# Moving the final threshold count of batches 2 and 3 from VectorE to a fifth ScalarE Sign round, with the semaphore counts renumbered

A Trainium2 kernel in raw Bass, reviewed for correctness before it was run.

## The reference

~~~python
import numpy as np
import jax
import jax.numpy as jnp
def _softmax(x, axis=-1):
    return jax.nn.softmax(x, axis=axis)
def _gelu(x):
    return jax.nn.gelu(x, approximate=True)
def _silu(x):
    return jax.nn.silu(x)
def _sigmoid(x):
    return jax.nn.sigmoid(x)
def _layernorm(x, axis=-1, eps=1e-05):
    m = jnp.mean(x, axis=axis, keepdims=True)
    v = jnp.var(x, axis=axis, keepdims=True)
    return (x - m) / jnp.sqrt(v + eps)
def _scatter_add(tgt, idx, src, axis=0):
    return tgt.at[idx].add(src)
def _segment_sum(src, seg, n):
    return jax.ops.segment_sum(src, seg, n)
kernel_name = 'mk_xattn_ffn_d1_seqx_r4_c53b2c'
def setup_inputs(seed: int=0):
    np.random.seed(seed)
    _w = jnp.asarray
    def _rec_inputs():
        import jax
        import jax.numpy as jnp
        _rk = jax.random.key(seed)
        x = 0.5 + 0.2887 * jax.random.normal(jax.random.fold_in(_rk, 1), (4, 512, 512), jnp.float32)
        _lenS = 512 - jax.random.randint(jax.random.fold_in(_rk, 7), (4,), 0, max(1, 512 // 4) + 1, jnp.int32)
        _lenS2 = 512 - jax.random.randint(jax.random.fold_in(_rk, 8), (4,), 0, max(1, 512 // 4) + 1, jnp.int32)
        _ctx_512P = jax.random.normal(jax.random.fold_in(_rk, 11), (4, 16, 128), jnp.float32)
        _ctx_512c = jax.random.dirichlet(jax.random.fold_in(_rk, 511), 0.3 * jnp.ones((16,), jnp.float32), (4, 512))
        _ctx_512t = jnp.einsum('bsk,bkd->bsd', _ctx_512c, _ctx_512P)
        _ctx_512t = _ctx_512t * jax.lax.rsqrt(jnp.mean(jnp.square(_ctx_512t)) + 1e-12) * 0.953939
        ctx_512 = -0.000392918 + 0.999932 * (_ctx_512t + 0.3 * jax.random.normal(jax.random.fold_in(_rk, 611), (4, 512, 128), jnp.float32))
        return (x, ctx_512)
    x, ctx_512 = _rec_inputs()
    def _L0_xattn_setup():
        import jax, jax.numpy as jnp
        import numpy as np
        B, N, D = (16, 512, 128)
        H = 4
        TOP_K_RATIO = 0.3
        key = jax.random.key(seed)
        k1, k2, k3, k4 = jax.random.split(key, 4)
        h = jax.random.normal(k1, (B, N, D), dtype=jnp.float32)
        adj_raw = jax.random.uniform(k2, (B, N, N), dtype=jnp.float32)
        lim = 1.0 / np.sqrt(D)
        Wq = jax.random.uniform(k3, (D, D), minval=-lim, maxval=lim, dtype=jnp.float32)
        Wk = jax.random.uniform(k4, (D, D), minval=-lim, maxval=lim, dtype=jnp.float32)
        gamma_raw = jnp.float32(-0.85)
        return {'h': h, 'adj_raw': adj_raw, 'Wq': Wq, 'Wk': Wk, 'gamma_raw': gamma_raw}
    _L0_xattn_all = _L0_xattn_setup()
    _L0_xattn_in = {k: v for k, v in _L0_xattn_all.items() if k in ('Wq', 'Wk', 'gamma_raw')}
    del _L0_xattn_all
    def _L0_ffn_setup():
        import jax, jax.numpy as jnp
        import numpy as np
        EPS = 1e-05
        RMS_EPS = 1e-06
        def _rmsnorm(x):
            return x * jax.lax.rsqrt(jnp.mean(x * x, axis=-1, keepdims=True) + RMS_EPS)
        def _act_quant(x):
            scale = 127.0 / jnp.clip(jnp.max(jnp.abs(x), axis=-1, keepdims=True), EPS)
            q = jnp.round(jnp.clip(x * scale, -128.0, 127.0)) / scale
            return x + jax.lax.stop_gradient(q - x)
        def _weight_quant(w):
            scale = 1.0 / jnp.clip(jnp.mean(jnp.abs(w)), EPS)
            q = jnp.round(jnp.clip(w * scale, -1.0, 1.0)) / scale
            return w + jax.lax.stop_gradient(q - w)
        def _bitlinear(x, w):
            xq = _act_quant(_rmsnorm(x))
            wq = _weight_quant(w)
            return jnp.einsum('bsi,oi->bso', xq, wq)
        key = jax.random.key(seed)
        k1, k2, k3, k4 = jax.random.split(key, 4)
        B, S, D, F = (2, 512, 512, 2048)
        x = jax.random.normal(k1, (B, S, D), dtype=jnp.float32)
        w_gate = jax.random.normal(k2, (F, D), dtype=jnp.float32) * 0.02
        w_up = jax.random.normal(k3, (F, D), dtype=jnp.float32) * 0.02
        w_down = jax.random.normal(k4, (D, F), dtype=jnp.float32) * 0.02
        return {'x': x, 'w_gate': w_gate, 'w_up': w_up, 'w_down': w_down}
    _L0_ffn_all = _L0_ffn_setup()
    _L0_ffn_in = {k: v for k, v in _L0_ffn_all.items() if k in ('w_gate', 'w_up', 'w_down')}
    del _L0_ffn_all
    return {'x': x, 'ctx_512': ctx_512, 'L0_xattn_Wq': _L0_xattn_in['Wq'], 'L0_xattn_Wk': _L0_xattn_in['Wk'], 'L0_xattn_gamma_raw': _L0_xattn_in['gamma_raw'], 'L0_ffn_w_gate': _L0_ffn_in['w_gate'], 'L0_ffn_w_up': _L0_ffn_in['w_up'], 'L0_ffn_w_down': _L0_ffn_in['w_down']}
def reference(x, ctx_512, L0_xattn_Wq, L0_xattn_Wk, L0_xattn_gamma_raw, L0_ffn_w_gate, L0_ffn_w_up, L0_ffn_w_down):
    import jax
    import jax.numpy as jnp
    def _L0_xattn_ref(h, adj_raw, Wq, Wk, gamma_raw):
        import jax, jax.numpy as jnp
        import numpy as np
        B, N, D = (16, 512, 128)
        H = 4
        TOP_K_RATIO = 0.3
        b, n, dm = h.shape
        d = dm // H
        Q = (h @ Wq.T).reshape(b, n, H, d).transpose(0, 2, 1, 3)
        K = (h @ Wk.T).reshape(b, n, H, d).transpose(0, 2, 1, 3)
        sim = jnp.einsum('bhnd,bhmd->bnm', Q, K) / (jnp.sqrt(jnp.float32(d)) * H)
        k = max(1, int(n * TOP_K_RATIO))
        topk_vals = jax.lax.top_k(sim, k)[0]
        threshold = topk_vals[:, :, -1:]
        sparse_mask = (sim >= threshold).astype(sim.dtype)
        A_learned = jax.nn.sigmoid(sim) * sparse_mask
        A_learned = (A_learned + jnp.swapaxes(A_learned, -1, -2)) * 0.5
        gamma = jax.nn.sigmoid(gamma_raw)
        return (1.0 - gamma) * adj_raw + gamma * A_learned
    def _L0_ffn_ref(x, w_gate, w_up, w_down):
        import jax, jax.numpy as jnp
        import numpy as np
        EPS = 1e-05
        RMS_EPS = 1e-06
        def _rmsnorm(x):
            return x * jax.lax.rsqrt(jnp.mean(x * x, axis=-1, keepdims=True) + RMS_EPS)
        def _act_quant(x):
            scale = 127.0 / jnp.clip(jnp.max(jnp.abs(x), axis=-1, keepdims=True), EPS)
            q = jnp.round(jnp.clip(x * scale, -128.0, 127.0)) / scale
            return x + jax.lax.stop_gradient(q - x)
        def _weight_quant(w):
            scale = 1.0 / jnp.clip(jnp.mean(jnp.abs(w)), EPS)
            q = jnp.round(jnp.clip(w * scale, -1.0, 1.0)) / scale
            return w + jax.lax.stop_gradient(q - w)
        def _bitlinear(x, w):
            xq = _act_quant(_rmsnorm(x))
            wq = _weight_quant(w)
            return jnp.einsum('bsi,oi->bso', xq, wq)
        gate = jax.nn.silu(_bitlinear(x, w_gate))
        up = _bitlinear(x, w_up)
        return _bitlinear(gate * up, w_down)
    x = x + _L0_xattn_ref(ctx_512, _layernorm(x, axis=-1), L0_xattn_Wq, L0_xattn_Wk, L0_xattn_gamma_raw)
    x = x + _L0_ffn_ref(_layernorm(x, axis=-1), L0_ffn_w_gate, L0_ffn_w_up, L0_ffn_w_down)
    return x
_drawn_inputs = setup_inputs
def setup_inputs(seed=0):
    import zlib
    import numpy as np
    out = dict(_drawn_inputs(seed))
    spreads = {}
    factors = {}
    for name, (base, spread) in spreads.items():
        noise = np.random.default_rng([zlib.crc32(name.encode()), seed]).standard_normal(out[name].shape)
        drawn = base * np.exp(spread * noise) if base else spread * noise
        out[name] = jnp.asarray(drawn.astype(out[name].dtype))
    for name, factor in factors.items():
        out[name] = (out[name] * factor).astype(out[name].dtype)
    return out
~~~

## The kernel before

This version passed the check below.

Parts that the change does not touch are left out, as marked.

~~~python
from contextlib import ExitStack
import concourse.bass as bass
from concourse import mybir
P = 128
F32 = mybir.dt.float32
BF16 = mybir.dt.bfloat16
I32 = mybir.dt.int32
I16 = mybir.dt.int16
I8 = mybir.dt.int8
ALU = mybir.AluOpType
ACT = mybir.ActivationFunctionType
AX = mybir.AxisListType
BIG = 3.0e38
HEADS, TOP_K_RATIO = 4, 0.3
LN_EPS, RMS_EPS, Q_EPS = 1e-5, 1e-6, 1e-5
def build(nc, x, ctx_h, Wq, Wk, gamma_raw, w_gate, w_up, w_down, out):
    B, N, D = x.shape
    DM = ctx_h.shape[2]
    F = w_gate.shape[0]
    NT = N // P
    KD = D // P
    KF = F // P
    HF = F // 2
    TILES = B * NT
    GROUP = 2048
    K_TOP = max(1, int(N * TOP_K_RATIO))
    SIM_SCALE = 1.0 / (float(DM // HEADS) ** 0.5 * HEADS)
    AIM = K_TOP - 4.5
    START_Z = 0.525
    STEPS = (1 / 170, 1 / 250, 1 / 250, 1 / 500)
    ROUNDS = 4
    BISECTIONS = 300
    WARM = 11
    assert NT == 4 and DM == P and F == 2048 and N == D == 512
    with ExitStack() as stack:
        def sb(name, shape, dt=F32):
            return stack.enter_context(nc.sbuf_tensor(name, shape, dt))
        def ps(name, shape, dt=F32):
            return stack.enter_context(nc.psum_tensor(name, shape, dt))
        def sem(name):
            return stack.enter_context(nc.semaphore(name))
        X = sb("X", [P, B, NT, D])
        C = sb("C", [P, B, NT, DM])
        WgT = sb("WgT", [P, F // P, KD, P], BF16)
        WuT = sb("WuT", [P, F // P, KD, P], BF16)
        WdT = sb("WdT", [P, KF, D], BF16)
        identf = sb("identf", [P, P])
        onesf = sb("onesf", [P, P])
        wqk = sb("wqk", [P, 2, DM])
        M = sb("M", [P, DM])
        place = sb("place", [P, 8])
        halfc = sb("halfc", [P, 2])
        gam = sb("gam", [P, 8])
        wsum = sb("wsum", [P, 3, 4])
        wm = sb("wm", [P, 3])
        ws = sb("ws", [P, 3])
        S0 = sb("S0", [P, 4 * GROUP])
        S1 = sb("S1", [P, 4 * GROUP])
        STAGE = [S0, S1, S0]
        QUANT = [WdT[:, :, :].rearrange("p k d -> p (k d)").rearrange("p (g s f) -> p g s f", g=4, s=2)]
        QUANT += [s_[:, :].bitcast(BF16).rearrange("p (g s f) -> p g s f", g=4, s=2)[:, :, :, 0:GROUP // 2]
                  for s_ in STAGE[1:]]
        h = S1[:, 0:2 * F].rearrange("p (a f) -> p a f", a=2)
        S1b = S1[:, 2 * F:4 * F].bitcast(BF16)
        hq = S1b[:, 0:2 * F].rearrange("p (a f) -> p a f", a=2)
        hqT = S1b[:, 2 * F:4 * F].rearrange("p (a k m) -> p a k m", a=2, k=KF)
        sg = sb("sg", [P, 2, HF])
        junk_h = sb("junk_h", [P, F], I8)
        junk_c = sb("junk_c", [P, NT, N], I8)
        junk_x = sb("junk_x", [P, 2, N], I8)
        junk_w = [d_[:, :, :, :].rearrange("p a k d -> p (a k d)").rearrange("p (g f) -> p g f", g=4)
# ... lines 72 to 74 left out
        GT = sb("GT", [P, N])
        ROWS = [sb(f"rows{k}", [P, NT, N]) for k in range(2)]
        SIG = sb("sig", [P, NT, N])
        mask = sb("mask", [P, N])
        qx = sb("qx", [P, NT, D], BF16)
        xqT = sb("xqT", [P, NT, KD, P], BF16)
        bnx = sb("bnx", [P, NT, 6])
        mvx = sb("mvx", [P, NT, 2])
        bns = sb("bns", [P, NT, 6])
        mvs = sb("mvs", [P, NT, 2])
        lnc = sb("lnc", [P, 4, NT])
        srch = sb("srch", [P, 8, NT])
        sd, nthr, thr_t, cs, c_fin, off, thr, ptmp = (srch[:, k, :] for k in range(8))
        m8 = sb("m8", [P, NT, 8])
        pick = sb("pick", [P, NT, 8])
        miss = sb("miss", [P, NT])
        flag = sb("flag", [P, 2])
        brk = sb("brk", [P, 7, NT])
        xs = sb("xs", [P, 9, NT])
        sumx, ssx, amx, var_x, rr, m_x, dx, amf, qsx = (xs[:, k, :] for k in range(9))
        gsc = sb("gsc", [P, 2, NT])
        usc = sb("usc", [P, 2, NT])
        su2 = sb("su2", [P, 2, NT])
        sud = sb("sud", [P, 2, NT])
        hfl = sb("hfl", [P, 2, NT])
        ssh = sb("ssh", [P, 4])
        amh = sb("amh", [P, 4])
        amc = sb("amc", [P, 4])
        aml = sb("aml", [P, 1])
        qh = sb("qh", [P, 4])
        dh = sb("dh", [P, 4])
        hsc = sb("hsc", [P, 6])
        G = ps("G", [P, HF])
        U = ps("U", [P, HF])
        DN = ps("DN", [P, 512])
        AT = ps("AT", [P, 512])
        SIM = ps("SIM", [P, 512])
        TR = ps("TR", [P, 512])
        def at_bank(a, j):
            return (TR, AT, SIM, TR if a else DN)[j]
        def down_bank(i):
            return (DN, AT, SIM, TR)[i % NT] if i >= TILES - NT else DN
        def sim_bank(a, j):
            if a == 0:
                return (SIM[:, :], TR[:, :], U[:, 0:512], U[:, 512:1024])[j]
            if a == 1:
                return (G[:, 0:512], G[:, 512:1024], U[:, 0:512], U[:, 512:1024])[j]
            return SIM[:, :]
        s_small = sem("s_small")
        s_ctx = sem("s_ctx")
        s_ctx2 = [sem(f"s_ctx2_{k}") for k in range(2)]
        s_xin = [sem(f"s_xin{k}") for k in range(B)]
        s_win = [[sem(f"s_win{w}_{g}") for g in range(4)] for w in range(3)]
        s_const = sem("s_const")
        s_wabs_act = sem("s_wabs_act")
        s_wabs_dve = sem("s_wabs_dve")
        s_wtot = sem("s_wtot")
        s_wscale = sem("s_wscale")
        s_wi = sem("s_wi")
        s_wq = sem("s_wq")
        s_wt = [[sem(f"s_wt{w}_{g}") for g in range(4)] for w in range(3)]
        s_warm = sem("s_warm")
        s_m = sem("s_m")
        s_msb = sem("s_msb")
        s_gam = sem("s_gam")
        s_gamc = sem("s_gamc")
        ctxT_psum = sem("ctxT_psum")
        hT_ready = sem("hT_ready")
        gt_psum = sem("gt_psum")
        GT_ready = sem("GT_ready")
        sim_psum = sem("sim_psum")
        sim_ready = sem("sim_ready")
        tanh_ready = sem("tanh_ready")
        sig_ready = sem("sig_ready")
        xstat = sem("xstat")
        simstat = sem("simstat")
        thr_act = sem("thr_act")
        thr_dve = sem("thr_dve")
        cnt_act = sem("cnt_act")
        miss_ready = sem("miss_ready")
        flag_psum = sem("flag_psum")
        a_ready = sem("a_ready")
# ... lines 157 to 181 left out
        ABS_ACT = ((1,), (0, 1, 2, 3), (0, 1, 2, 3))
        n_act = [sum(len(ABS_ACT[v]) for v in range(w + 1)) for w in range(3)]
        n_dve = [4 * (w + 1) - n_act[w] for w in range(3)]
        W_ORDER = [(0, 1, 2, 3), (0, 1, 2, 3), (0, 1, 2, 3)]
        block = stack.enter_context(nc.Block())
        def w_turn(w, g):
            return 4 * w + W_ORDER[w].index(g)
        @block.sync
        def _(sp):
# ... lines 191 to 194 left out
            def w_load(w, src, g):
                if w < 2:
                    sp.dma_start(STAGE[w][:, g * GROUP:(g + 1) * GROUP].rearrange("p (c d) -> p c d", d=D),
                                 src[g * 512:(g + 1) * 512, :].rearrange("(c p) d -> p c d", p=P)
                                 ).then_inc(s_win[w][g], 16)
                else:
                    sp.wait_ge(s_wq, w_turn(0, g) + 1)
                    sp.dma_start(S0[:, g * GROUP:(g + 1) * GROUP], src[g * P:(g + 1) * P, :]).then_inc(s_win[2][g], 16)
# ... lines 203 to 206 left out
            def w_transpose(w, g):
                sp.wait_ge(s_wq, w_turn(w, g) + 1)
                if w == 0:
                    sp.dma_start_transpose(WgT[:, 4 * g:4 * g + 4].rearrange("p c k m -> p (c k) m"),
                                           QUANT[0][:, g].rearrange("p s f -> p (s f)")).then_inc(s_wt[0][g], 16)
                    return
                for s in range(2):
                    if w == 1:
                        o = WuT[:, 4 * g + 2 * s:4 * g + 2 * s + 2].rearrange("p c k m -> p (c k) m")
                    else:
                        o = WdT[:, 8 * s:8 * s + 8, g * P:(g + 1) * P]
                    sp.dma_start_transpose(o, QUANT[w][:, g, s, :]).then_inc(s_wt[w][g], 16)
# ... lines 219 to 253 left out
        def _(pe):
# ... lines 255 to 277 left out
            def a_transposes(a, *js):
                pe.wait_ge(a_ready, NT * a + NT)
                for j in js:
                    if j == 1 and a + 1 < B:
                        pe.wait_ge(GT_ready, a + 2)
                    if j == 0:
                        pe.wait_ge(x1_ready, NT * a) if a else pe.wait_ge(sim_ready, 2)
                    if j == 1 and a:
                        pe.wait_ge(x1_ready, NT * a - 2)
                    if j == 2:
                        pe.wait_ge(sim_ready, NT * min(a + 2, B) if a else 1)
                    if j == 3:
                        pe.wait_ge(x1_ready, NT * a + 1) if a else pe.wait_ge(s_wscale, 2)
                    for s in range(NT):
                        last = nc.tensor.transpose(at_bank(a, j)[:, s * P:(s + 1) * P], SIG[:, s, j * P:(j + 1) * P],
                                                   identf[:, :])
                    last.then_inc(aT_psum, 1)
            def miss_total(a):
                pe.wait_ge(miss_ready, a + 1)
                pe.wait_ge(GT_ready, min(a + 2, B))
                if a:
                    pe.wait_ge(x1_ready, NT * a - 2)
                nc.tensor.matmul(AT[:, 0:NT], onesf[:, :], miss[:, :], start=True, stop=True).then_inc(flag_psum, 1)
            def warm(n, w):
                pe.wait_ge(qx_ready, 1) if w else pe.wait_ge(xc_ready, 1)
                pe.wait_ge(sim_ready, 2 * NT)
                for k in range(n):
                    nc.tensor.matmul(U[:, 0:P], onesf[:, :], onesf[:, :], start=True, stop=True)
            def gate(u):
# ... lines 307 to 310 left out
                if i == 0:
                    pe.wait_ge(s_wt[0][2 * hs], 16)
                    pe.wait_ge(s_wt[0][2 * hs + 1], 16)
                pe.wait_ge(silu_done, u) if u else pe.wait_ge(sim_ready, NT + 2)
                for c in range(2):
                    n = 2 * hs + c
# ... lines 317 to 320 left out
            def up(u):
                i, hs = divmod(u, 2)
                t = i % NT
                pe.wait_ge(mul_done, u) if u else pe.wait_ge(sim_ready, 2 * NT)
                if i == 0:
                    pe.wait_ge(s_wt[1][2 * hs], 32)
# ... lines 327 to 333 left out
            def down(i, hs):
# ... lines 335 to 338 left out
                if hs == 0:
# ... lines 340 to 343 left out
                    elif i <= TILES - NT:
                        pe.wait_ge(final_done, i)
                    else:
                        pe.wait_ge(x1_ready, NT * B)
                for k in range(hs * KF // 2, (hs + 1) * KF // 2):
# ... lines 349 to 376 left out
            gate(11); up(11); a_transposes(2, 2); down(2, 0); gate(12); a_transposes(2, 3); down(2, 1); gate(13)
            up(12); down(3, 0); down(3, 1); up(13); gate(14); up(14); down(4, 0); down(4, 1); gate(15); up(15)
            gate(16); up(16); down(5, 0); gate(17); down(5, 1); up(17); gate(18); down(6, 0); miss_total(3)
            down(6, 1); up(18); gate(19); up(19); gate(20); up(20); down(7, 0); a_transposes(3, 0)
            a_transposes(3, 1); a_transposes(3, 2); gate(21); up(21); a_transposes(3, 3); down(7, 1); gate(22)
            up(22); gate(23); up(23); down(8, 0); gate(24); up(24); gate(25); down(8, 1); gate(26); up(25)
            gate(27); up(26); down(9, 0); down(9, 1); up(27); gate(28); up(28); down(10, 0); down(10, 1); gate(29)
            up(29); gate(30); up(30); down(11, 0); down(11, 1); gate(31); down(12, 0); down(12, 1); up(31)
            down(13, 0); down(13, 1); down(14, 0); down(14, 1); down(15, 0); down(15, 1)
        @block.scalar
        def _(act):
            A = nc.scalar.activation
            def evac_hT(a):
                act.wait_ge(ctxT_psum, a + 1)
                if a:
                    act.wait_ge(sim_psum, NT * a)
                A(hT[:, :], AT[:, :], ACT.Copy).then_inc(hT_ready, 1)
            def evac_GT(a):
                act.wait_ge(gt_psum, a + 1)
                A(GT[:, :], AT[:, :], ACT.Copy).then_inc(GT_ready, 1)
            def sims(a, *js):
                for j in js:
                    act.wait_ge(sim_psum, NT * a + j + 1)
                    if a >= 2 and j == 0:
                        act.wait_ge(xi_ready, NT * (a - 1))
                    A(ROWS[a % 2][:, j, :], sim_bank(a, j), ACT.Copy).then_inc(sim_ready, 1)
            def tanhs(a, *js):
                for j in js:
                    act.wait_ge(sim_ready, NT * a + j + 1)
                    if a and j == 0:
                        act.wait_ge(aT_psum, NT * a)
                        act.wait_ge(w_ready, NT * a)
                    A(SIG[:, j, :], ROWS[a % 2][:, j, :], ACT.Tanh, scale=0.5).then_inc(tanh_ready, 1)
            def counts(a, r, p):
                act.wait_ge(thr_act, 2 * (ROUNDS * a + r) + p + 1)
                if a and r == 0:
                    act.wait_ge(cnt_act, NT * ROUNDS * a)
                for j in (2 * p, 2 * p + 1):
                    A(junk_c[:, j, :], ROWS[a % 2][:, j, :], ACT.Sign, bias=nthr[:, j:j + 1],
                      accum_out=cs[:, j:j + 1]).then_inc(cnt_act, 1)
            def centre(a, *js):
                for j in js:
                    act.wait_ge(x1_ready, NT * a + j + 1)
                    A(ROWS[a % 2][:, j, :], X[:, a, j, :], ACT.Identity, bias=sumx[:, j:j + 1],
                      scale=-float(D)).then_inc(xc_ready, 1)
            def x_squares(a, *js):
                for j in js:
                    act.wait_ge(x1_ready, NT * a + j + 1)
                    if NT * a + j >= 2:
                        act.wait_ge(ssx_ready, NT * a + j - 1)
                    A(junk_x[:, j % 2, :], X[:, a, j, :], ACT.Square, bias=sumx[:, j:j + 1], scale=-float(D),
                      accum_out=ssx[:, j:j + 1]).then_inc(ssx_ready, 1)
            def silu(u):
                i, hs = divmod(u, 2)
                b, t = divmod(i, NT)
                if u % (2 * NT) == 0:
                    act.wait_ge(xcoef, b + 1)
                act.wait_ge(g_psum, u + 1)
                if u >= 2:
                    act.wait_ge(mul_done, u - 1)
                A(sg[:, u % 2, :], G[:, :], ACT.Silu, scale=gsc[:, b % 2, t:t + 1]).then_inc(silu_done, 1)
            def squares(i):
                act.wait_ge(mul_done, 2 * i + 2)
                if i:
                    act.wait_ge(ssh_ready, i)
                if i >= 4:
                    act.wait_ge(hcoef, i - 3)
                A(junk_h[:, :], h[:, i % 2, :], ACT.Square, accum_out=ssh[:, i % 4:i % 4 + 1]).then_inc(ssh_ready, 1)
            def w_abs(w, *groups):
                for g in groups:
                    act.wait_ge(s_win[w][g], 16)
                    if w:
                        act.wait_ge(s_wabs_act, n_act[w - 1])
                    if w == 2:
                        act.wait_ge(s_wt[0][g], 16)
                    A(junk_w[w][:, g, :], STAGE[w][:, g * GROUP:(g + 1) * GROUP], ACT.Abs,
                      accum_out=wsum[:, w, g:g + 1]).then_inc(s_wabs_act, 1)
            def w_round(w, *groups):
                for g in groups:
                    act.wait_ge(s_wscale, w + 1)
                    A(QUANT[w][:, g].bitcast(I16),
                      STAGE[w][:, g * GROUP:(g + 1) * GROUP].rearrange("p (s f) -> p s f", s=2),
                      ACT.Copy, scale=ws[:, w:w + 1]).then_inc(s_wi, 1)
            act.wait_ge(s_small, 48)
            A(gam[:, 1:2], gam[:, 0:1], ACT.Tanh, scale=0.5).then_inc(s_gam, 1)
            act.wait_ge(s_m, 1)
            A(M[:, :], DN[:, 0:DM], ACT.Copy, scale=SIM_SCALE).then_inc(s_msb, 1)
            evac_hT(0); evac_GT(0); sims(0, 0); sims(0, 1); sims(0, 2); sims(0, 3); w_abs(0, 1); counts(0, 0, 0)
            counts(0, 0, 1); counts(0, 1, 0); counts(0, 1, 1); counts(0, 2, 0); counts(0, 2, 1); evac_hT(1)
            counts(0, 3, 0); counts(0, 3, 1); evac_GT(1); tanhs(0, 0); tanhs(0, 1); tanhs(0, 2); tanhs(0, 3)
            w_abs(1, 0); w_abs(1, 1); w_abs(1, 2); w_abs(1, 3); sims(1, 0); sims(1, 1); sims(1, 2); sims(1, 3)
            counts(1, 0, 0); w_round(1, 0); counts(1, 0, 1); counts(1, 1, 0); w_round(1, 1); counts(1, 1, 1)
            counts(1, 2, 0); centre(0, 0); x_squares(0, 0); centre(0, 1); x_squares(0, 1); centre(0, 2)
            counts(1, 2, 1); counts(1, 3, 0); evac_hT(2); counts(1, 3, 1); x_squares(0, 2); centre(0, 3)
            evac_GT(2); tanhs(1, 0); w_abs(2, 3); w_round(1, 2); w_abs(2, 0); w_abs(2, 1); x_squares(0, 3)
            w_abs(2, 2); w_round(1, 3); sims(2, 0); silu(0); tanhs(1, 1); tanhs(1, 2); tanhs(1, 3); sims(2, 1)
            silu(1); sims(2, 2); w_round(2, 0); sims(2, 3); w_round(2, 1); w_round(2, 2); counts(2, 0, 0)
            counts(2, 0, 1); silu(2); counts(2, 1, 0); counts(2, 1, 1); silu(3); counts(2, 2, 0); w_round(2, 3)
            squares(0); silu(4); centre(1, 0); centre(1, 1); x_squares(1, 0); x_squares(1, 1); counts(2, 2, 1)
            centre(1, 2); centre(1, 3); silu(5); counts(2, 3, 0); counts(2, 3, 1); silu(6); evac_hT(3)
            x_squares(1, 2); x_squares(1, 3); squares(1); tanhs(2, 0); tanhs(2, 1); silu(7); tanhs(2, 2)
            evac_GT(3); squares(2); tanhs(2, 3); sims(3, 0); sims(3, 1); silu(8); silu(9); squares(3); sims(3, 2)
            squares(4); silu(10); sims(3, 3); centre(2, 0); centre(2, 1); silu(11); counts(3, 0, 0)
            counts(3, 0, 1); counts(3, 1, 0); silu(12); counts(3, 1, 1); counts(3, 2, 0); counts(3, 2, 1)
            x_squares(2, 0); silu(13); x_squares(2, 1); centre(2, 2); centre(2, 3); counts(3, 3, 0)
            counts(3, 3, 1); squares(5); squares(6); silu(14); tanhs(3, 0); tanhs(3, 1); x_squares(2, 2)
            x_squares(2, 3); silu(15); silu(16); squares(7); silu(17); tanhs(3, 2); silu(18); squares(8)
            tanhs(3, 3); silu(19); squares(9); silu(20); silu(21); centre(3, 0); centre(3, 1); x_squares(3, 0)
            x_squares(3, 1); centre(3, 2); centre(3, 3); x_squares(3, 2); silu(22); x_squares(3, 3); silu(23)
            squares(10); silu(24); silu(25); silu(26); silu(27); squares(11); squares(12); squares(13); silu(28)
            silu(29); silu(30); silu(31); squares(14); squares(15)
        @block.vector
        def _(dve):
            V = nc.vector
            def sim_stats(a, *js):
                for j in js:
                    dve.wait_ge(sim_ready, NT * a + j + 1)
                    V.bn_stats(bns[:, j, :], ROWS[a % 2][:, j, 0:N // 2])
                dve.drain()
                for j in js:
                    last = V.bn_aggr(mvs[:, j, :], bns[:, j, :])
                last.then_inc(simstat, 1)
            def x_stats(a, *js):
                if js[0] == 0:
                    dve.wait_ge(s_xin[a], 16)
                for j in js:
                    V.bn_stats(bnx[:, j, :], X[:, a, j, :])
                dve.drain()
                for j in js:
                    last = V.bn_aggr(mvx[:, j, :], bnx[:, j, :])
                last.then_inc(xstat, 1)
            def rank(a, j):
                if j % 2 == 0:
                    dve.wait_ge(thr_dve, 2 * a + j // 2 + 1)
                V.tensor_scalar(mask[:, :], ROWS[a % 2][:, j, :], thr_t[:, j:j + 1], None, ALU.is_ge, ALU.add,
                                accum_out=c_fin[:, j:j + 1])
                dve.drain()
                V.scalar_tensor_tensor(mask[:, :], mask[:, :], -BIG, ROWS[a % 2][:, j, :], ALU.mult, ALU.add)
                dve.drain()
                V.max(m8[:, j, :], mask[:, :])
                dve.drain()
            def note_misses(a):
                V.tensor_scalar(off, c_fin, AIM, None, ALU.subtract)
                dve.drain()
                V.tensor_tensor(miss[:, :], off, off, ALU.mult)
                dve.drain()
                V.tensor_scalar(miss[:, :], miss[:, :], 16.0, None, ALU.is_gt).then_inc(miss_ready, 1)
            def threshold(a):
                for j in range(NT):
                    V.scalar_tensor_tensor(pick[:, j, :], place[:, :], off[:, j:j + 1], m8[:, j, :],
                                           ALU.is_equal, ALU.mult)
                dve.drain()
                V.tensor_reduce(thr, pick[:, :, :], AX.X, ALU.add)
                dve.drain()
            def masked(a, *js):
                for j in js:
                    dve.wait_ge(sig_ready, NT * a + j + 1)
                    V.scalar_tensor_tensor(SIG[:, j, :], ROWS[a % 2][:, j, :], thr[:, j:j + 1], SIG[:, j, :],
                                           ALU.is_ge, ALU.mult).then_inc(a_ready, 1)
            def x1(a, *js):
                for j in js:
                    dve.wait_ge(w_ready, NT * a + j + 1)
                    dve.wait_ge(aT_psum, NT * a + j + 1)
                    V.scalar_tensor_tensor(X[:, a, j, :], at_bank(a, j)[:, :], 1.0, X[:, a, j, :], ALU.mult, ALU.add,
                                           accum_out=sumx[:, j:j + 1]).then_inc(x1_ready, 1)
            def x_absmax(a, *js):
                for j in js:
                    dve.wait_ge(xc_ready, NT * a + j + 1)
                    V.tensor_reduce(amx[:, j:j + 1], ROWS[a % 2][:, j, :], AX.X, ALU.max, apply_absolute_value=True)
            def x_scale(a, *js):
                c = slice(js[0], js[-1] + 1)
                dve.drain()
                V.tensor_scalar(amf[:, c], amx[:, c], D * Q_EPS * (LN_EPS * RMS_EPS) ** 0.5, 1.0 / 127.0,
                                ALU.max, ALU.mult)
                dve.drain()
                V.reciprocal(qsx[:, c], amf[:, c]).then_inc(qsx_ready, len(js))
            def x_cast(a, *js):
# ... lines 554 to 556 left out
            def general_path(a):
                dve.wait_ge(flag_psum, a + 1)
                V.tensor_reduce(flag[0:1, 0:1], AT[0:1, 0:NT], AX.X, ALU.add)
                dve.drain()
                missed = dve.value_load(flag[0:1, 0:1].bitcast(I32))
                lo, hi, mid, c, up, dl, dr = (brk[:, k, :] for k in range(7))
                rows = ROWS[a % 2]
                with dve.If(missed != 0):
                    V.tensor_reduce(lo, rows[:, :, :], AX.X, ALU.min)
                    V.tensor_reduce(hi, rows[:, :, :], AX.X, ALU.max)
                    V.tensor_reduce(dl, rows[:, :, :], AX.X, ALU.max, apply_absolute_value=True)
                    dve.drain()
                    V.tensor_scalar(dl, dl, 1e-6, 1e-37, ALU.mult, ALU.add)
                    dve.drain()
                    V.tensor_tensor(hi, dl, hi, ALU.add)
                    dve.drain()
                    with dve.Fori(0, BISECTIONS):
                        V.tensor_scalar(dl, lo, 0.5, None, ALU.mult)
                        dve.drain()
                        V.scalar_tensor_tensor(mid, hi, 0.5, dl, ALU.mult, ALU.add)
                        dve.drain()
                        for j in range(NT):
                            V.tensor_scalar(mask[:, :], rows[:, j, :], mid[:, j:j + 1], None, ALU.is_ge, ALU.add,
                                            accum_out=c[:, j:j + 1])
                            dve.drain()
# ... lines 582 to 587 left out
                    for j in range(NT):
                        V.tensor_scalar(mask[:, :], rows[:, j, :], hi[:, j:j + 1], None, ALU.is_ge, ALU.add,
                                        accum_out=c_fin[:, j:j + 1])
                        dve.drain()
                        V.scalar_tensor_tensor(mask[:, :], mask[:, :], -BIG, rows[:, j, :], ALU.mult, ALU.add)
                        dve.drain()
                        V.max(m8[:, j, :], mask[:, :])
                        dve.drain()
                    V.tensor_scalar(off, c_fin, float(K_TOP - 8), float(K_TOP - 1), ALU.max, ALU.min)
                    dve.drain()
                    V.tensor_scalar(off, off, AIM, None, ALU.subtract)
                    dve.drain()
            def mul(u):
# ... lines 601 to 608 left out
            def h_absmax(i):
                dve.wait_ge(mul_done, 2 * i + 2)
                V.tensor_reduce(amh[:, i % 4:i % 4 + 1], h[:, i % 2, :], AX.X, ALU.max, apply_absolute_value=True)
            def last_absmax(hs):
                i = TILES - 1
                dve.wait_ge(mul_done, 2 * i + hs + 1)
                V.tensor_reduce(amh[:, i % 4:i % 4 + 1] if hs == 0 else aml[:, 0:1],
                                h[:, i % 2, hs * HF:(hs + 1) * HF], AX.X, ALU.max, apply_absolute_value=True)
            def last_scale():
                i, c = TILES - 1, slice((TILES - 1) % 4, (TILES - 1) % 4 + 1)
                dve.wait_ge(hcoef, i - 3)
                dve.drain()
                V.scalar_tensor_tensor(amh[:, c], amh[:, c], aml[:, 0:1], hfl[:, (B - 1) % 2, NT - 1:NT],
                                       ALU.max, ALU.max)
                dve.drain()
                V.tensor_scalar(amc[:, c], amh[:, c], 1.0 / 127.0, None, ALU.mult)
# ... lines 625 to 638 left out
            def h_scale(i):
# ... lines 640 to 644 left out
                dve.drain()
                V.tensor_scalar(amc[:, c], amh[:, c], hfl[:, b % 2, t:t + 1], 1.0 / 127.0, ALU.max, ALU.mult)
                dve.drain()
                V.reciprocal(qh[:, c], amc[:, c]).then_inc(qh_ready, 1)
# ... lines 649 to 651 left out
            def final(i):
# ... lines 653 to 655 left out
                V.scalar_tensor_tensor(X[:, b, t, :], down_bank(i)[:, :], dh[:, i % 4:i % 4 + 1], X[:, b, t, :],
                                       ALU.mult, ALU.add).then_inc(final_done, 1)
            def w_scale(w):
                dve.wait_ge(s_wtot, w + 1)
                V.tensor_reduce(wm[:, w:w + 1], DN[:, 0:4], AX.X, ALU.add)
                dve.drain()
                V.tensor_scalar(wm[:, w:w + 1], wm[:, w:w + 1], 1.0 / (F * D), Q_EPS, ALU.mult, ALU.max)
                dve.drain()
                V.reciprocal(ws[:, w:w + 1], wm[:, w:w + 1]).then_inc(s_wscale, 1)
            def w_abs(w, *groups):
                for g in groups:
                    dve.wait_ge(s_win[w][g], 16)
                    V.tensor_reduce(wsum[:, w, g:g + 1], STAGE[w][:, g * GROUP:(g + 1) * GROUP], AX.X, ALU.add,
                                    apply_absolute_value=True).then_inc(s_wabs_dve, 1)
            def w_quant(w, *groups):
                for g in groups:
# ... lines 672 to 675 left out
                    if w == 0:
# ... lines 677 to 679 left out
                        dve.drain()
                    else:
                        dve.wait_ge(s_wi, n - 3)
                    V.tensor_scalar(q, q.bitcast(I16), 1.0, -1.0, ALU.min, ALU.max).then_inc(s_wq, 1)
            w_abs(0, 0); sim_stats(0, 0, 1); sim_stats(0, 2, 3); x_stats(0, 0, 1); x_stats(0, 2, 3); w_abs(0, 2)
            w_abs(0, 3); w_scale(0); w_quant(0, 0); w_quant(0, 1); w_quant(0, 2); rank(0, 0); rank(0, 1)
# ... lines 686 to 708 left out
            x_absmax(3, 2); x_absmax(3, 3); x_scale(3, 0, 1, 2, 3); mul(22); final(7); x_cast(3, 0, 1); mul(23)
            h_absmax(10); h_cast(9); h_scale(10); h_absmax(11); x_cast(3, 2, 3); mul(24); h_scale(11); mul(25)
            h_cast(10); final(8); h_absmax(12); mul(26); h_floor(3); h_scale(12); final(9); mul(27); h_cast(11)
            mul(28); h_absmax(13); h_cast(12); h_scale(13); final(10); mul(29); mul(30); h_absmax(14); final(11)
            h_scale(14); h_cast(13); h_cast(14); last_absmax(0); mul(31); last_absmax(1); last_scale()
            last_round(0); last_round(1); final(12); final(13); final(14); final(15)
        @block.gpsimd
        def _(pool):
            G_ = nc.gpsimd
            rsq, root = (halfc[:, k:k + 1] for k in range(2))
            def bc(col, n):
                return col.to_broadcast([P, n])
            G_.memset(onesf[:, :], 1.0).then_inc(s_const, 1)
            G_.memset(identf[:, :], 0.0)
            for k, v in enumerate((-0.5, 0.5)):
                G_.memset(halfc[:, k:k + 1], v)
            for k in range(8):
                G_.memset(place[:, k:k + 1], 3.5 - k)
            pool.drain()
            G_.affine_select(out=identf[:, :], in_=identf[:, :], compare_op=ALU.not_equal, fill=1.0,
                             base=0, pattern=[[-1, P]], channel_multiplier=1).then_inc(s_const, 4)
            pool.wait_ge(s_gam, 1)
            G_.tensor_scalar(gam[:, 2:3], gam[:, 1:2], 0.125, 0.125, ALU.mult, ALU.add)
            G_.tensor_scalar(gam[:, 3:4], gam[:, 1:2], -0.5, 0.5, ALU.mult, ALU.add)
            G_.tensor_scalar(gam[:, 4:5], gam[:, 1:2], 0.5, -0.5, ALU.mult, ALU.add)
            pool.drain()
            def sigmoids(a, *js):
                for j in js:
                    pool.wait_ge(tanh_ready, NT * a + j + 1)
                    G_.tensor_scalar(SIG[:, j, :], SIG[:, j, :], gam[:, 2:3], gam[:, 2:3],
                                     ALU.mult, ALU.add).then_inc(sig_ready, 1)
            def first_threshold(a, p):
                js = slice(2 * p, 2 * p + 2)
                pool.wait_ge(simstat, 2 * a + p + 1)
                G_.tensor_tensor(sd[:, js], mvs[:, js, 1], bc(root, 2), ALU.pow)
                pool.drain()
                G_.tensor_scalar(ptmp[:, js], sd[:, js], -START_Z, 0.0, ALU.mult, ALU.add)
                pool.drain()
                G_.tensor_tensor(nthr[:, js], ptmp[:, js], mvs[:, js, 0], ALU.subtract).then_inc(thr_act, 1)
            def update(a, r, p):
                js = slice(2 * p, 2 * p + 2)
                pool.wait_ge(cnt_act, NT * (ROUNDS * a + r) + 2 * p + 2)
                g = STEPS[r] / 2
                G_.tensor_scalar(ptmp[:, js], cs[:, js], N - 2 * AIM, g, ALU.add, ALU.mult)
                pool.drain()
                G_.tensor_tensor(ptmp[:, js], ptmp[:, js], sd[:, js], ALU.mult)
                pool.drain()
                last = G_.tensor_tensor(nthr[:, js], nthr[:, js], ptmp[:, js], ALU.subtract)
                if r < ROUNDS - 1:
                    last.then_inc(thr_act, 1)
                else:
                    pool.drain()
                    G_.tensor_scalar(thr_t[:, js], nthr[:, js], -1.0, 0.0, ALU.mult, ALU.add).then_inc(thr_dve, 1)
            def ln_coef(a):
                pool.wait_ge(xstat, 2 * a + 2)
                G_.tensor_scalar(lnc[:, 3, :], mvx[:, :, 1], LN_EPS, 1.0, ALU.add, ALU.mult)
                pool.drain()
                G_.tensor_tensor(lnc[:, 0, :], lnc[:, 3, :], bc(rsq, NT), ALU.pow)
                pool.drain()
                G_.tensor_scalar(lnc[:, 1, :], lnc[:, 0, :], gam[:, 3:4], 1.0, ALU.mult, ALU.add)
                G_.tensor_scalar(lnc[:, 3, :], lnc[:, 0, :], gam[:, 4:5], 0.0, ALU.mult, ALU.add)
                pool.drain()
                G_.tensor_tensor(lnc[:, 2, :], lnc[:, 3, :], mvx[:, :, 0], ALU.mult)
                pool.drain()
            def lnx(a, *js):
                for j in js:
                    G_.tensor_scalar(X[:, a, j, :], X[:, a, j, :], lnc[:, 1, j:j + 1], lnc[:, 2, j:j + 1],
                                     ALU.mult, ALU.add)
            def add_a(a, *js):
                pool.drain()
                for j in js:
                    pool.wait_ge(a_ready, NT * a + j + 1)
                    G_.tensor_tensor(X[:, a, j, :], X[:, a, j, :], SIG[:, j, :], ALU.add).then_inc(w_ready, 1)
            def x_coef(a):
                pool.wait_ge(ssx_ready, NT * a + NT)
                G_.tensor_scalar(var_x, ssx, (1.0 + RMS_EPS) / float(D) ** 3, LN_EPS * RMS_EPS, ALU.mult, ALU.add)
                pool.drain()
                G_.tensor_tensor(rr, var_x, bc(rsq, NT), ALU.pow)
                pool.drain()
                pool.wait_ge(qsx_ready, NT * a + NT)
                G_.tensor_tensor(m_x, rr, amx, ALU.mult)
                pool.drain()
                G_.tensor_scalar(dx, m_x, D * Q_EPS, 1.0 / (127.0 * D), ALU.max, ALU.mult)
                pool.drain()
                pool.wait_ge(s_wscale, 2)
# ... lines 794 to 799 left out
            def x_round(a, *js):
                for j in js:
                    pool.wait_ge(qsx_ready, NT * a + j + 1)
                    if a:
                        pool.wait_ge(xqT_ready[j], 16 * a)
                    G_.tensor_scalar(qx[:, j, :].bitcast(I16), ROWS[a % 2][:, j, :], qsx[:, j:j + 1], -1.0,
                                     ALU.mult, ALU.mult).then_inc(xi_ready, 1)
            def d_coef(b):
# ... lines 808 to 811 left out
            def h_coef(i, n):
# ... lines 813 to 817 left out
                pool.drain()
                G_.tensor_scalar(v, v, F * RMS_EPS, 1.0, ALU.add, ALU.mult)
                pool.wait_ge(qh_ready, i + n)
                G_.tensor_tensor(m, amc[:, c], sud[:, b % 2, ts], ALU.mult)
# ... lines 822 to 855 left out
_INS = ["x", "ctx_512", "L0_xattn_Wq", "L0_xattn_Wk", "L0_xattn_gamma_raw", "L0_ffn_w_gate", "L0_ffn_w_up",
        "L0_ffn_w_down"]
def kernel(**inputs):
    import numpy as _np
    import concourse.bacc as _bacc
    from concourse import mybir as _mybir
    from concourse.bass_utils import run_bass_kernel_spmd as _run
    nc = _bacc.Bacc("TRN2", target_bir_lowering=False, num_devices=1)
    arrays, args = {}, []
    for name in _INS:
# ... lines 866 to 869 left out
        args.append(nc.dram_tensor(f"in_{name}", a.shape, _mybir.dt.from_np(a.dtype), kind="ExternalInput").ap())
    shape = arrays["in_x"].shape
    args.append(nc.dram_tensor("out_0", shape, _mybir.dt.float32, kind="ExternalOutput").ap())
    build(nc, *args)
    r = _run(nc, [arrays], core_ids=[0])
    return r.results[0]["out_0"]
~~~

## The change

For the batches in `ACT_LAST`, the pass on VectorE that compares each row with its final threshold and counts the hits is replaced by one more Sign activation on ScalarE. That activation writes its signs as uint8, so the rows above the threshold become a ready 0/1 mask, and its accumulator gives the count. VectorE then only applies the mask and takes the top eight, and `note_misses` derives `off` from `cs` and also flags a value equal to the threshold. `rounds_to(a)` renumbers `thr_act` and `cnt_act` for the batches that have five rounds.

~~~diff
--- before.py
+++ after.py
@@ -6,8 +6,9 @@
 BF16 = mybir.dt.bfloat16
 I32 = mybir.dt.int32
 I16 = mybir.dt.int16
 I8 = mybir.dt.int8
+U8 = mybir.dt.uint8
 ALU = mybir.AluOpType
 ACT = mybir.ActivationFunctionType
 AX = mybir.AxisListType
 BIG = 3.0e38
@@ -28,8 +29,9 @@
     AIM = K_TOP - 4.5
     START_Z = 0.525
     STEPS = (1 / 170, 1 / 250, 1 / 250, 1 / 500)
     ROUNDS = 4
+    ACT_LAST = (2, 3)
     BISECTIONS = 300
     WARM = 11
     assert NT == 4 and DM == P and F == 2048 and N == D == 512
     with ExitStack() as stack:
@@ -111,8 +113,10 @@
         SIM = ps("SIM", [P, 512])
         TR = ps("TR", [P, 512])
         def at_bank(a, j):
             return (TR, AT, SIM, TR if a else DN)[j]
+        def rounds_to(a):
+            return ROUNDS * a + sum(k < a for k in ACT_LAST)
         def down_bank(i):
             return (DN, AT, SIM, TR)[i % NT] if i >= TILES - NT else DN
         def sim_bank(a, j):
             if a == 0:
@@ -407,13 +411,15 @@
                         act.wait_ge(aT_psum, NT * a)
                         act.wait_ge(w_ready, NT * a)
                     A(SIG[:, j, :], ROWS[a % 2][:, j, :], ACT.Tanh, scale=0.5).then_inc(tanh_ready, 1)
             def counts(a, r, p):
-                act.wait_ge(thr_act, 2 * (ROUNDS * a + r) + p + 1)
+                act.wait_ge(thr_act, 2 * (rounds_to(a) + r) + p + 1)
                 if a and r == 0:
-                    act.wait_ge(cnt_act, NT * ROUNDS * a)
+                    act.wait_ge(cnt_act, NT * rounds_to(a))
+                    if a - 1 in ACT_LAST:
+                        act.wait_ge(miss_ready, a)
                 for j in (2 * p, 2 * p + 1):
-                    A(junk_c[:, j, :], ROWS[a % 2][:, j, :], ACT.Sign, bias=nthr[:, j:j + 1],
+                    A(junk_c[:, j, :].bitcast(U8) if r == ROUNDS else junk_c[:, j, :], ROWS[a % 2][:, j, :], ACT.Sign, bias=nthr[:, j:j + 1],
                       accum_out=cs[:, j:j + 1]).then_inc(cnt_act, 1)
             def centre(a, *js):
                 for j in js:
                     act.wait_ge(x1_ready, NT * a + j + 1)
@@ -472,15 +478,15 @@
             w_abs(2, 2); w_round(1, 3); sims(2, 0); silu(0); tanhs(1, 1); tanhs(1, 2); tanhs(1, 3); sims(2, 1)
             silu(1); sims(2, 2); w_round(2, 0); sims(2, 3); w_round(2, 1); w_round(2, 2); counts(2, 0, 0)
             counts(2, 0, 1); silu(2); counts(2, 1, 0); counts(2, 1, 1); silu(3); counts(2, 2, 0); w_round(2, 3)
             squares(0); silu(4); centre(1, 0); centre(1, 1); x_squares(1, 0); x_squares(1, 1); counts(2, 2, 1)
-            centre(1, 2); centre(1, 3); silu(5); counts(2, 3, 0); counts(2, 3, 1); silu(6); evac_hT(3)
+            centre(1, 2); centre(1, 3); silu(5); counts(2, 3, 0); counts(2, 4, 0); counts(2, 3, 1); counts(2, 4, 1); silu(6); evac_hT(3)
             x_squares(1, 2); x_squares(1, 3); squares(1); tanhs(2, 0); tanhs(2, 1); silu(7); tanhs(2, 2)
             evac_GT(3); squares(2); tanhs(2, 3); sims(3, 0); sims(3, 1); silu(8); silu(9); squares(3); sims(3, 2)
             squares(4); silu(10); sims(3, 3); centre(2, 0); centre(2, 1); silu(11); counts(3, 0, 0)
             counts(3, 0, 1); counts(3, 1, 0); silu(12); counts(3, 1, 1); counts(3, 2, 0); counts(3, 2, 1)
-            x_squares(2, 0); silu(13); x_squares(2, 1); centre(2, 2); centre(2, 3); counts(3, 3, 0)
-            counts(3, 3, 1); squares(5); squares(6); silu(14); tanhs(3, 0); tanhs(3, 1); x_squares(2, 2)
+            x_squares(2, 0); silu(13); x_squares(2, 1); centre(2, 2); centre(2, 3); counts(3, 3, 0); counts(3, 4, 0)
+            counts(3, 3, 1); counts(3, 4, 1); squares(5); squares(6); silu(14); tanhs(3, 0); tanhs(3, 1); x_squares(2, 2)
             x_squares(2, 3); silu(15); silu(16); squares(7); silu(17); tanhs(3, 2); silu(18); squares(8)
             tanhs(3, 3); silu(19); squares(9); silu(20); silu(21); centre(3, 0); centre(3, 1); x_squares(3, 0)
             x_squares(3, 1); centre(3, 2); centre(3, 3); x_squares(3, 2); silu(22); x_squares(3, 3); silu(23)
             squares(10); silu(24); silu(25); silu(26); silu(27); squares(11); squares(12); squares(13); silu(28)
@@ -504,9 +510,19 @@
                 dve.drain()
                 for j in js:
                     last = V.bn_aggr(mvx[:, j, :], bnx[:, j, :])
                 last.then_inc(xstat, 1)
+            def rank_signs(a, j):
+                dve.wait_ge(cnt_act, NT * (rounds_to(a) + ROUNDS) + j + 1)
+                V.scalar_tensor_tensor(mask[:, :], junk_c[:, j, :].bitcast(U8), -BIG, ROWS[a % 2][:, j, :],
+                                       ALU.mult, ALU.add)
+                dve.drain()
+                V.max(m8[:, j, :], mask[:, :])
+                dve.drain()
             def rank(a, j):
+                if a in ACT_LAST:
+                    rank_signs(a, j)
+                    return
                 if j % 2 == 0:
                     dve.wait_ge(thr_dve, 2 * a + j // 2 + 1)
                 V.tensor_scalar(mask[:, :], ROWS[a % 2][:, j, :], thr_t[:, j:j + 1], None, ALU.is_ge, ALU.add,
                                 accum_out=c_fin[:, j:j + 1])
@@ -515,8 +531,17 @@
                 dve.drain()
                 V.max(m8[:, j, :], mask[:, :])
                 dve.drain()
             def note_misses(a):
+                if a in ACT_LAST:
+                    V.tensor_scalar(off, cs, 0.5, N / 2 - AIM, ALU.mult, ALU.add)
+                    V.scalar_tensor_tensor(c_fin, m8[:, :, 0], -1.0, nthr, ALU.mult, ALU.is_equal)
+                    dve.drain()
+                    V.tensor_tensor(miss[:, :], off, off, ALU.mult)
+                    dve.drain()
+                    V.scalar_tensor_tensor(miss[:, :], miss[:, :], 16.0, c_fin, ALU.is_gt,
+                                           ALU.max).then_inc(miss_ready, 1)
+                    return
                 V.tensor_scalar(off, c_fin, AIM, None, ALU.subtract)
                 dve.drain()
                 V.tensor_tensor(miss[:, :], off, off, ALU.mult)
                 dve.drain()
@@ -739,23 +764,25 @@
                                      ALU.mult, ALU.add).then_inc(sig_ready, 1)
             def first_threshold(a, p):
                 js = slice(2 * p, 2 * p + 2)
                 pool.wait_ge(simstat, 2 * a + p + 1)
+                if a - 1 in ACT_LAST:
+                    pool.wait_ge(miss_ready, a)
                 G_.tensor_tensor(sd[:, js], mvs[:, js, 1], bc(root, 2), ALU.pow)
                 pool.drain()
                 G_.tensor_scalar(ptmp[:, js], sd[:, js], -START_Z, 0.0, ALU.mult, ALU.add)
                 pool.drain()
                 G_.tensor_tensor(nthr[:, js], ptmp[:, js], mvs[:, js, 0], ALU.subtract).then_inc(thr_act, 1)
             def update(a, r, p):
                 js = slice(2 * p, 2 * p + 2)
-                pool.wait_ge(cnt_act, NT * (ROUNDS * a + r) + 2 * p + 2)
+                pool.wait_ge(cnt_act, NT * (rounds_to(a) + r) + 2 * p + 2)
                 g = STEPS[r] / 2
                 G_.tensor_scalar(ptmp[:, js], cs[:, js], N - 2 * AIM, g, ALU.add, ALU.mult)
                 pool.drain()
                 G_.tensor_tensor(ptmp[:, js], ptmp[:, js], sd[:, js], ALU.mult)
                 pool.drain()
                 last = G_.tensor_tensor(nthr[:, js], nthr[:, js], ptmp[:, js], ALU.subtract)
-                if r < ROUNDS - 1:
+                if r < ROUNDS - 1 or a in ACT_LAST:
                     last.then_inc(thr_act, 1)
                 else:
                     pool.drain()
                     G_.tensor_scalar(thr_t[:, js], nthr[:, js], -1.0, 0.0, ALU.mult, ALU.add).then_inc(thr_dve, 1)
~~~

## The check

The check is the build for the chip, then a run in the instruction-level simulator with its race detector on. The run must end, and the outputs must be finite and agree with the reference within bounds. The ways it can end:

A. it passes
B. a data race: two accesses to the same memory (SBUF, PSUM or DRAM) that nothing orders, a PSUM bank conflict among them
C. a semaphore race: a wait that different increments can meet, or an increment or clear that is not ordered with a wait and can change what the wait sees
D. deadlock or hang: instructions wait on each other for ever, whether the build finds the cycle, the simulator stops, or the run times out
E. NaN or inf turns up in an output or on the way
F. wrong values: finite, but they differ from the reference by more than the check allows
G. a read of memory that was never written or still holds another tile's data, or an access out of bounds
H. the build refuses the kernel: no space, an operand or instruction that the hardware rules do not allow, or a check of the builder such as low-precision accumulation
I. the chip stops the program with an error

## The review, before the run

**`thr_act` totals.** `rounds_to` gives 0, 4, 8, 13 for batches 0 to 3. A batch in `ACT_LAST` raises `thr_act` 2 + 4·2 = 10 times, since `update` now always increments there. That equals 2·(ROUNDS+1), so the totals match. For batch 2, `counts(2,3,0)` waits for 23, `counts(2,3,1)` for 24, `counts(2,4,0)` for 25 and `counts(2,4,1)` for 26. Those are the updates (r2,p0), (r2,p1), (r3,p0) and (r3,p1), provided the Pool list, which is not shown, keeps p0 before p1.

**`cnt_act` order (least trust).** The totals match, but the formulas assume both halves of round r finish before any half of round r+1. ScalarE now issues `counts(2, 3, 0); counts(2, 4, 0); counts(2, 3, 1); counts(2, 4, 1)`.
- After round 2 of batch 2 the semaphore stands at 4·(8+3) = 44.
- The four calls then take it to 46, 48, 50 and 52.
- `update(2,3,1)` waits on `NT * (rounds_to(a) + r) + 2 * p + 2` = 4·11 + 4 = 48.
- 48 is reached by `counts(2,4,0)`, before `counts(2,3,1)` has run.

Pool may therefore read `cs[:, 2:4]` while `counts(2,3,1)` writes it through `accum_out=cs[:, j:j + 1]`. Pool also rewrites `nthr[:, 2:4]` while that activation reads it as `bias=nthr[:, j:j + 1]`. `counts(2,3,1)` needs only `thr_act` 24, which is already met, so both start off the same event.

Nothing visible later orders the pair. `counts(2,4,1)` waits for 26, which this early update supplies. Its writes to `cs[:, 2:4]` and `junk_c[:, 2:4]` thus lose their semaphore chain from `counts(2,3,1)` too.

Batch 3 repeats it. Its base is 52, with 64 after three rounds, then 66, 68, 70 and 72. `update(3,3,1)` waits for 4·16 + 4 = 68, which is `counts(3,4,0)`. Only a Pool step in the unshown list that waits on a later ScalarE result could hide this, and the change adds none.

**p0 half.** `update(2,3,0)` waits for 46, which is `counts(2,3,0)`. This is correct.

**`rank_signs`.** It waits for 49+j. The needed values are 47, 48, 51 and 52, so the wait is late for j = 0 and 1 and exact for j = 2 and 3. It is safe.

**Reuse across batches.** `counts(3,0,·)` waits `miss_ready` 3 before overwriting `junk_c` and `cs`. `first_threshold(3,·)` waits the same before overwriting `nthr`. `note_misses(2)` reads `cs`, `nthr` and `m8` before that increment. Safe.

**`note_misses` on VectorE.** The first two instructions write `off` and `c_fin`, which do not overlap, and a drain precedes each use. `nthr` reaches VectorE through `thr_act` 26 and `cnt_act` 52.

**Deadlock.** `counts(2,4,0)` needs `update(2,3,0)`, which needs only the preceding `counts(2,3,0)`. `rank_signs(2,0)` needs nothing from Pool beyond `update(2,3,0)`. No cycle is visible; the Pool list leaves a small doubt.

**Numerics.** The count is (N + cs)/2, so `off` = cs/2 + N/2 − AIM is right. An equal value has Sign 0, stays unmasked, appears as `m8[:, :, 0]`, and is flagged by comparing its negative with `nthr`. The uint8 mask needs −1 to saturate to 0. If it became 255, 255·3e38 would overflow fp32 to −inf. The shown code does not settle this, but VectorE uses the mask only after `cnt_act` has passed the 48 that releases the unordered access above.

**Build.** I8 to U8 is a same-size bitcast. The operand shapes agree: `[P, N]` for the mask, and `[P, 4]` for `m8[:, :, 0]` against `nthr`. The accumulator is fp32.

Chances: A 5%, B 84%, C 2%, D 3%, E 2%, F 2%, G 0.5%, H 1%, I 0.5%.

Forecast: B

## The result

The version failed with a data race.

~~~text
RaceCondition: Single-core race (core 0)
READ(srch) without proper synchronization with prior op WRITE(srch) which is Activation instruction #115, but this READ is only synchronized with Activation instructions through #114.
Prior Instruction I-1590 : ACT Activation wait:S[thr_act]>=24 out=[dt.int8@junk_c_set+1024:[[2048, 128], [1, 512]], dt.float32@srch_set+14:[[32, 128], [1, 1]]] in=[dt.float32@rows0_set+1024:[[2048, 128], [1, 512]], dt.float32@srch_set+6:[[32, 128], [1, 1]], 1, 0] func=ActivationFunctionType.Sign  update:S[cnt_act]++1
Current Instruction I-3253 :  PL TensorScalarPtr wait:S[cnt_act]>=48 out=[dt.float32@srch_set+30:[[32, 128], [1, 2]]] in=[dt.float32@srch_set+14:[[32, 128], [1, 2]], 215, 0.001] op0=AluOpType.add reverse0=False op1=AluOpType.mult reverse1=False apply_transpose=False is_tensor_scalar_addr=False is_scalar_tensor_tensor=False is_tensor_tensor_scan=False negate_second_output=False 
~~~

## The repair

A later version passed the same check. Against the failing version:

~~~diff
--- before.py
+++ after.py
@@ -473,25 +473,25 @@
             w_abs(1, 0); w_abs(1, 1); w_abs(1, 2); w_abs(1, 3); sims(1, 0); sims(1, 1); sims(1, 2); sims(1, 3)
             counts(1, 0, 0); w_round(1, 0); counts(1, 0, 1); counts(1, 1, 0); w_round(1, 1); counts(1, 1, 1)
             counts(1, 2, 0); centre(0, 0); x_squares(0, 0); centre(0, 1); x_squares(0, 1); centre(0, 2)
             counts(1, 2, 1); counts(1, 3, 0); evac_hT(2); counts(1, 3, 1); x_squares(0, 2); centre(0, 3)
             evac_GT(2); tanhs(1, 0); w_abs(2, 3); w_round(1, 2); w_abs(2, 0); w_abs(2, 1); x_squares(0, 3)
             w_abs(2, 2); w_round(1, 3); sims(2, 0); silu(0); tanhs(1, 1); tanhs(1, 2); tanhs(1, 3); sims(2, 1)
             silu(1); sims(2, 2); w_round(2, 0); sims(2, 3); w_round(2, 1); w_round(2, 2); counts(2, 0, 0)
             counts(2, 0, 1); silu(2); counts(2, 1, 0); counts(2, 1, 1); silu(3); counts(2, 2, 0); w_round(2, 3)
             squares(0); silu(4); centre(1, 0); centre(1, 1); x_squares(1, 0); x_squares(1, 1); counts(2, 2, 1)
-            centre(1, 2); centre(1, 3); silu(5); counts(2, 3, 0); counts(2, 4, 0); counts(2, 3, 1); counts(2, 4, 1); silu(6); evac_hT(3)
+            centre(1, 2); centre(1, 3); silu(5); counts(2, 3, 0); counts(2, 3, 1); counts(2, 4, 0); counts(2, 4, 1); silu(6); evac_hT(3)
             x_squares(1, 2); x_squares(1, 3); squares(1); tanhs(2, 0); tanhs(2, 1); silu(7); tanhs(2, 2)
             evac_GT(3); squares(2); tanhs(2, 3); sims(3, 0); sims(3, 1); silu(8); silu(9); squares(3); sims(3, 2)
             squares(4); silu(10); sims(3, 3); centre(2, 0); centre(2, 1); silu(11); counts(3, 0, 0)
             counts(3, 0, 1); counts(3, 1, 0); silu(12); counts(3, 1, 1); counts(3, 2, 0); counts(3, 2, 1)
-            x_squares(2, 0); silu(13); x_squares(2, 1); centre(2, 2); centre(2, 3); counts(3, 3, 0); counts(3, 4, 0)
-            counts(3, 3, 1); counts(3, 4, 1); squares(5); squares(6); silu(14); tanhs(3, 0); tanhs(3, 1); x_squares(2, 2)
+            x_squares(2, 0); silu(13); x_squares(2, 1); centre(2, 2); centre(2, 3); counts(3, 3, 0)
+            counts(3, 3, 1); counts(3, 4, 0); counts(3, 4, 1); squares(5); squares(6); silu(14); tanhs(3, 0); tanhs(3, 1); x_squares(2, 2)
             x_squares(2, 3); silu(15); silu(16); squares(7); silu(17); tanhs(3, 2); silu(18); squares(8)
             tanhs(3, 3); silu(19); squares(9); silu(20); silu(21); centre(3, 0); centre(3, 1); x_squares(3, 0)
             x_squares(3, 1); centre(3, 2); centre(3, 3); x_squares(3, 2); silu(22); x_squares(3, 3); silu(23)
             squares(10); silu(24); silu(25); silu(26); silu(27); squares(11); squares(12); squares(13); silu(28)
             silu(29); silu(30); silu(31); squares(14); squares(15)
         @block.vector
         def _(dve):
             V = nc.vector
             def sim_stats(a, *js):
~~~

## Which parts matter

Each of these was run through the same check:

- only the part of the repair at lines 482 to 482 (from `centre(1, 2); centre(1, 3); silu(5); counts(2, 3, 0); counts(2, 4, 0);`) of the failing version: failed with a data race, as before
- only the part of the repair at lines 487 to 488 (from `x_squares(2, 0); silu(13); x_squares(2, 1); centre(2, 2); centre(2, 3)`) of the failing version: failed with a data race, as before

## Why

**The fault.** The single semaphore `cnt_act` counts the sign passes of both column pairs. The wait in `update`, `pool.wait_ge(cnt_act, NT * (rounds_to(a) + r) + 2 * p + 2)`, is a position in a fixed sequence: pair 0 then pair 1 of round r, before anything of round r+1. The changed ScalarE list breaks that sequence with `counts(2, 3, 0); counts(2, 4, 0); counts(2, 3, 1); counts(2, 4, 1)`.

**The arithmetic for batch 2.** `rounds_to(2)` is 8, so after rounds 0 to 2 `cnt_act` stands at 4·11 = 44. Each `counts` call adds two.
- `counts(2,3,0)` brings it to 46 and releases `update(2,3,0)`, which is correct.
- `counts(2,4,0)` brings it to 48.
- `update(2,3,1)` waits for 4·(8+3) + 2 + 2 = 48, so it is released here.
- `counts(2,3,1)`, which writes the sums that `update(2,3,1)` reads, comes next in ScalarE order and only then raises the value to 50.

**The message matches this.** `srch` has eight rows of four columns. Offset 14 is row 3, column 2, so it is `cs[:, 2]`; offset 6 is `nthr[:, 2]`.
- The prior instruction waits for `thr_act` 24 = 2·(8+3) + 1 + 1, reads `rows0` and writes int8 at column offset 1024. That is j = 2 of `counts(2,3,1)`; an int8 output means r is not `ROUNDS`.
- The current instruction waits for `cnt_act` 48, reads two columns from offset 14, adds 215 = 512 − 2·148.5 and multiplies by 0.001 = `STEPS[3]/2`. That is the first instruction of `update(2,3,1)`.
- The wait proves Activation instructions only through #114, and the writer is #115. Pool is one activation short for column 2 and two short for column 3.

**Batch 3 repeats it.** Its base is 52, so the value is 64 after three rounds. `counts(3,3,0)` gives 66 and `counts(3,4,0)` gives 68, and `update(3,3,1)` waits for 4·16 + 4 = 68.

**The repair.** Both call lists return to `counts(a,3,0); counts(a,3,1); counts(a,4,0); counts(a,4,1)`. For batch 2 the value 48 is then reached only by the second activation of `counts(2,3,1)`, and for batch 3 the value 68 only by that of `counts(3,3,1)`. Pool's wait now covers the writer.

The repair also makes `rank_signs` exact. Its wait of 49+j for batch 2 meets the increment of column j in the last round. In the failing order, columns 0 and 1 were merely late. No wait formula changed, so this is a cure by restoring the order that the formulas encode, not a silencing of the check.

**Which parts are needed.** Both are. With only line 482 repaired, or only lines 487 to 488, the check still ends in a data race. This fits one independent fault per batch. The messages of those two runs are not printed, so the instruction each named is inferred.

**What is not settled.** The printed message names one access pair only. By the code, `update(2,3,1)` also rewrites `nthr[:, 2:4]` while `counts(2,3,1)` may still read it as bias; whether the detector would have reported that pair as well is not shown. Keeping the interleaved order and giving each column pair its own count semaphore is another option that the same arithmetic suggests; every wait on `cnt_act` would have to be recounted for it, and it was not run.

## On a chip

It is a real hazard on a chip as well: the Trainium skill, page "Trainium Architecture — The Big Picture", states that engines run in parallel and that unsynchronised concurrent access to the same memory is a real hazard, so Pool could step the threshold from the previous round's sign sums. By the code, the last sign pass still waits for `thr_act` 26 and counts against the finished `nthr`, and a count far from `AIM` is flagged for `general_path`, so the likely harm is more misses and lost time rather than certain wrong output. This is not run.

## The review in hindsight

The review forecast B and named the pair the tool reported. The deciding step was to write out the running value of `cnt_act` in the order of the ScalarE list and set it against Pool's wait: "48 is reached by `counts(2,4,0)`, before `counts(2,3,1)` has run." Comparing totals alone would have passed the change, because ten `thr_act` increments and five rounds of `cnt_act` do match, and the review said so before going on to the order.

It also carried the sum through batch 3 (68 against `counts(3,4,0)`), which the part runs bear out, since repairing one batch alone still races.

The numeric doubt it left open, whether −1 written as uint8 becomes 0, is answered for the simulator only indirectly, by the later version, which passed with that code unchanged; the conversion on a chip is not shown. No real flaw shows in the reasoning that led to the forecast.

## What to carry to other kernels

When one semaphore counts several interleaved streams, a wait computed by formula encodes an issue order as well as a total. After calls are inserted or reordered on the producing engine, write the running value beside each call and check that the awaited value is reached no earlier than by the last instruction whose result is read or whose input is overwritten. Repeat this for every batch or trip where the pattern recurs: here, repairing either batch alone still ended in a data race.
